# A change to a kernel

A Trainium2 kernel in raw Bass. Each change is traced through the code before it is run; then its result is given, and at the end why.

## The inputs

From the reference program:

~~~python
kernel_name = 'mk_seq_preln_d1_jaxref_r4_e4cb5b'
~~~

The reference program's inputs, by name, type and shape:

~~~text
L0_attn_x: float32 [8, 1024, 256]
L0_attn_ln1_g: float32 [256]
L0_attn_ln1_b: float32 [256]
L0_attn_ln2_g: float32 [256]
L0_attn_ln2_b: float32 [256]
L0_attn_Wr: float32 [256, 256]
L0_attn_Ww: float32 [256, 256]
L0_attn_Wk: float32 [256, 256]
L0_attn_Wv: float32 [256, 256]
L0_attn_Wo: float32 [256, 256]
L0_attn_time_decay: float32 [256]
L0_attn_time_first: float32 [256]
L0_attn_Wkey: float32 [1024, 256]
L0_attn_Wval: float32 [256, 1024]
L0_attn_Wrec: float32 [256, 256]
L0_ffn_expert_sel: float32 [32, 256]
L0_ffn_keys: float32 [32, 256, 128]
L0_ffn_values: float32 [32, 128, 256]
~~~

## The kernel

This version passes the check below. Parts that the changes do not touch are left out, as marked.

~~~python
from contextlib import ExitStack
import numpy as np
import concourse.bass as bass
from concourse import mybir
F32 = mybir.dt.float32
F32R = mybir.dt.float32r
BF16 = mybir.dt.bfloat16
U32 = mybir.dt.uint32
I32 = mybir.dt.int32
ALU = mybir.AluOpType
ACT = mybir.ActivationFunctionType
AX_X = mybir.AxisListType.X
P = 128
LN_EPS = 1e-5
WKV_EPS = 1e-8
B, S, D, F = 8, 1024, 256, 1024
E, DE, TOPK = 32, 128, 4
N = B * S
TILE = 512
NT = N // TILE
J = TILE // P
KD = D // P
KF = F // P
assert S == 2 * TILE and D == 256
ROW = D + TOPK
BLOCK = 256
SUB = BLOCK // P
MAIN = N - TILE
LIST = MAIN + BLOCK
OVERFLOW = E * LIST
EMPTY = OVERFLOW + TOPK * TILE
LIST_ROWS = EMPTY + BLOCK
assert (TOPK + 1) * (MAIN - TILE + 1) > MAIN * TOPK
RING = 8
UNIT = P
EARLY = ((N - TILE) * TOPK - E * (UNIT - 1)) // UNIT // (SUB * RING) * RING
UNITS = -(-((N * TOPK - E) // UNIT + E) // (SUB * RING)) * SUB * RING
# ... lines 38 to 43 stand in the diff
LOADS = 8
ROUND_FIRST = 6
FILLS = 4
FILL_SP = 16
FILL_RINGS = (E - FILL_SP) // FILLS
HEAD = SUB * RING
assert FILL_SP == FILLS * FILL_RINGS and HEAD <= EARLY * SUB
LIST_ENDS, PLANNED = 1, 2
LATE_Y = RING // 2 * SUB * D
EXPERT_WORDS = RING * SUB * D + RING // 2 * SUB * (2 * KD * DE + ROW + 2 * KD * P + 2 * P) + SUB * TOPK + RING * SUB
RESID_PIECES = 4
RESID_PIECE = N // P // RESID_PIECES
RESID_AHEAD = 2
PART = E // LOADS
SPACED = 2 * OUT_ROWS
C_IDENT, C_TRI, C_EXPERT, C_LIST, C_OUTROW, C_BLOCK = 0, 128, 256, 288, 320, 336
C_END = C_BLOCK + UNITS
def after(eng, sem, count):
    if isinstance(count, int) and count <= 0:
        return
    eng.wait_ge(sem, count)
def program(nc, x, w_time, w_out, w_rec, w_key, w_val, ln_params, decay_in, sel_in, expert_in,
            consts_in, out, lists, expert_rows, residual):
    with ExitStack() as whole:
        def sem(name):
            return whole.enter_context(nc.semaphore(name))
        def keep(name, shape, dt=F32):
            return whole.enter_context(nc.sbuf_tensor(name, shape, dt))
        consts = keep("consts", [P, C_END])
        gates = keep("gates", [P, N // P, TOPK])
        list_end = keep("list_end", [P, E])
        count = keep("count", [P, E])
        full = keep("full", [P, E])
        zeros = keep("zeros", [P, ROW])
# ... lines 78 to 92 left out
        plan_row = keep("plan_row", [P, UNITS], I32)
        plan_mark = keep("plan_mark", [P, UNITS])
        fill_row = keep("fill_row", [P, E], I32)
        plan_ready, plan_read = sem("plan_ready"), sem("plan_read")
        rows_odd = keep("rows_odd", [P, J, ROW])
        slot = keep("slot", [P, 2, J * TOPK], U32)
        experts_at = nc.sbuf_base
        plan_scratch_at, experts_end = experts_at + LATE_Y * 4, experts_at + EXPERT_WORDS * 4
        experts_split, filled, last_scattered, area_cleared = (
            sem(n) for n in ("experts_split", "filled", "last_scattered", "area_cleared"))
        scattered = [sem(f"scattered_{h}") for h in ("even", "odd")]
# ... lines 104 to 109 left out
        with ExitStack() as combine:
            summing = combine_phase(nc, combine, sem, locals())
            with nc.Block() as block:
                @block.sync
                def _(sp):
# ... lines 115 to 118 left out
                def _(pe):
# ... lines 120 to 123 left out
                def _(act):
# ... lines 125 to 128 left out
                def _(dve):
# ... lines 130 to 133 left out
                def _(pool):
# ... lines 135 to 140 left out
def mix_phase(nc, mix, sem, g):
    x, out = g["x"], g["out"]
    consts, gates, list_end, zeros = g["consts"], g["gates"], g["list_end"], g["zeros"]
    count, full = g["count"], g["full"]
    ones_bf, tri_bf, ident = g["ones_bf"], g["tri_bf"], g["ident"]
    residual, lists = g["residual"], g["lists"]
    values_hi, experts_lo, experts_raw = g["values_hi"], g["experts_lo"], g["experts_raw"]
    plan_ready, resid, resid_loaded = g["plan_ready"], g["resid"], g["resid_loaded"]
    plan_read = g["plan_read"]
    plan_expert, plan_row, plan_mark, fill_row = (g[n] for n in ("plan_expert", "plan_row", "plan_mark",
                                                                 "fill_row"))
    slot, scattered, last_scattered, filled, area_cleared, experts_split = (
        g[n] for n in ("slot", "scattered", "last_scattered", "filled", "area_cleared", "experts_split"))
# ... lines 154 to 205 left out
    xp = sb("xp", [P, 2, J, D])
# ... lines 207 to 227 left out
    chosen = sb("chosen", [P, J * TOPK, E])
    mask = sb("mask", [P, J, E], BF16)
    place = sb("place", [P, J, E])
    slot_f = sb("slot_f", [P, J * TOPK])
    out_row = sb("out_row", [P, J, TOPK])
    expert = sb("expert", [P, J, TOPK])
# ... lines 234 to 266 left out
    x1_stored = per("x1_stored_even x1_stored_odd")
# ... lines 268 to 277 left out
        y_ready, xp_ready, xn2_ready, xn2t_ready, klo_ready, cm_ready, x1_ready, x3_ready = per(
            "xn1_ready xn1t_ready ku_ready ev_ready den_ready num_ready carry_ready rden_ready "
            "thn_ready "
            "y_ready xp_ready xn2_ready xn2t_ready klo_ready cm_ready x1_ready x3_ready")
# ... lines 282 to 297 left out
    def landed(eng, sems, p, pair, back, each=1):
        after(eng, sems[(p - back) % 2], 16 * each * (pair + (p - back) // 2 + 1))
    STEPS = NT + 3
    OUTPUTS_AT, RANKS_AT, ROUTE_AT, ROUTE_LATE, YLOW_AT = 4, 5, 3, 4, 6
    def stages(t):
        if not isinstance(t, int):
            return True, True, True, True, True
        return t < NT, 1 <= t <= NT, 2 <= t <= NT + 1, t + 1 < NT, 3 <= t <= NT + 2
    def run(eng, step):
        for t in range(4):
            step(t, t % 2, t // 2)
        with eng.Fori(2, NT // 2 - 1) as pair:
            step(2 * pair, 0, pair)
            step(2 * pair + 1, 1, pair)
        for t in range(NT - 2, STEPS):
# ... lines 313 to 315 left out
    def on_sync(sp):
        sp.dma_start(x_sb[:, 0], x[0:TILE, :].rearrange("(j p) d -> p j d", p=P)).then_inc(x_loaded[0], 16)
        for name, to, source in (("decay", decay[:], "decay_in"), ("ln", ln[:], "ln_params"),
                                 ("t", raw_t[:], "w_time"), ("consts", consts[:], "consts_in"),
                                 ("o", raw_o[:], "w_out"), ("k", raw_k[:], "w_key"),
                                 ("r", raw_r[:], "w_rec"), ("v", raw_v[:], "w_val"),
                                 ("sel", sel[:], "sel_in")):
# ... lines 323 to 327 left out
        for row in range(OVERFLOW, LIST_ROWS, UNIT):
            sp.dma_start(lists[row:row + UNIT, :], zeros[:]).then_inc(area_cleared, 16)
        def step(t, p, pair):
            has_t, has_u, has_v, has_next, _ = stages(t)
            if has_next and not (isinstance(t, int) and t == 0):
                after(sp, xx_ready, t)
                sp.dma_start(x_sb[:, 1 - p], x[bass.ds((t + 1) * TILE, TILE), :]
                             .rearrange("(j p) d -> p j d", p=P)).then_inc(x_loaded[1 - p], 16)
            if has_v:
                after(sp, x1_ready, t - 1)
                sp.dma_start(residual[bass.ds((t - 2) * TILE, TILE), :]
                             .rearrange("(j p) d -> p j d", p=P), xp[:, p]).then_inc(x1_stored[p], 16)
            if isinstance(t, int) and t == NT:
                sp.wait_ge(o_ready, NT)
                sp.wait_ge(xp_ready, NT)
                sp.wait_ge(t2_ready, 2 * NT)
                for n in range(LOADS):
                    sp.dma_start(experts_raw[:, part(n), :], g["expert_in"][:, part(n), :]
                                 ).then_inc(experts_loaded[n], 16)
        run(sp, step)
        for stored in x1_stored:
            sp.wait_ge(stored, 16 * NT // 2)
        sp.wait_ge(val_ready, NT)
        for n in range(RESID_AHEAD):
            load_resid(sp, resid, residual, resid_loaded[0], n)
    def on_tensor(pe):
# ... lines 354 to 366 left out
        def t1(tile, q):
            after(pe, xn1_ready, tile + 1)
            after(pe, xn2t_ready, 2 * tile - 2)
            for k in range(KD):
                transposes(TR, xn1[:, q], k, t1_ready)
        def step(t, p, pair):
            has_t, has_u, has_v, has_next, _ = stages(t)
            U, V = t - 1, t - 2
            opening, closing = (isinstance(t, int) and t == n for n in (NT - 1, NT))
# ... lines 376 to 383 left out
            def branch_transposes():
                if has_v:
# ... lines 386 to 388 left out
                    for j in range(J):
                        for m in range(KD):
                            at = (j % 2) * D + m * P
                            mm = pe.transpose(ps[:, MISC + j // 2, at:at + P], th_c[:, m, j * P:(j + 1) * P], ident)
# ... lines 393 to 410 left out
            if has_t:
                for m in range(8):
                    if isinstance(t, int) and t == 1 and m < 2:
                        continue
                    if m == 0:
                        after(pe, xn1t_ready, 2 * t + 2)
                        after(pe, kr_ready, KF * (t - 1) - 1)
                        after(pe, rank_used, t - 2)
                    elif m == 1:
                        after(pe, kr_ready, KF * (t - 1))
# ... lines 421 to 445 left out
            def key(m):
# ... lines 447 to 450 left out
                if m < 2:
                    if has_t:
                        pe.wait_ge(ku_ready, 2 * t + m + 1)
                    elif m == 0:
                        after(pe, kr_ready, KF * U - 1)
                        pe.wait_ge(rank_used, V)
                    else:
                        after(pe, kr_ready, KF * U)
# ... lines 459 to 466 left out
            if has_v:
                after(pe, x3_ready, V + 1)
# ... lines 469 to 474 left out
            if has_u:
# ... lines 476 to 478 left out
                after(pe, x1_ready, U)
# ... lines 480 to 561 left out
    def plan_sums(pe):
        pe.wait_ge(plan_counts, 1)
        for n, lhs in enumerate((ones_bf[0:PARTS, :], spread[:, 0, :])):
# ... lines 565 to 568 left out
    def on_scalar(act):
# ... lines 570 to 579 left out
        def step(t, p, pair):
            has_t, has_u, has_v, has_next, _ = stages(t)
            U, V = t - 1, t - 2
            last = isinstance(t, int) and V == NT - 1
            opening = isinstance(t, int) and t == NT - 1
# ... lines 585 to 633 left out
            def square(m):
                if has_u:
                    act.wait_ge(kr_ready, KF * U + m + 1)
                    after(act, klo_ready, KF * U + m + 1 - KRING)
                    act.activation(ksq[:, m % KRING, :], kr[:, m % KRING, :], ACT.Square).then_inc(ksq_ready, 1)
                    act.activation(k_hi[:, m, :], kr[:, m % KRING, :], ACT.Square).then_inc(khi_ready, 1)
            def exponentials():
                if has_v:
                    act.wait_ge(logits_ready, V + 1)
                    after(act, mask_ready, V)
# ... lines 644 to 664 left out
            if has_v:
                landed(act, scattered, p, pair, 4, J * TOPK)
# ... lines 667 to 675 left out
            if has_next and not (isinstance(t, int) and t == 0):
                after(act, xp_ready, t)
                ln_apply(0, xn1[:, 1 - p], x_sb[:, 1 - p], t + 1, xn1_ready)
            if has_t:
                exponentials()
            square(3)
            if not has_t:
                exponentials()
            relu(7)
            if has_u:
                for m in range(KD):
                    act.wait_ge(rec_ready, KD * U + m + 1)
                    if isinstance(t, int) and U == 0 and m == 0:
                        act.wait_ge(setup_v, 5)
                    ins = act.activation(th_c[:, m, :], ps[:, MISC + m, :], ACT.Tanh, scale=0.5,
                                         bias=rec_bias[:, m:m + 1])
                ins.then_inc(thc_ready, 1)
            if opening:
                y_high()
            if has_next:
                hi1(t + 1)
            square(4)
            square(5)
            if not opening:
                y_high()
            square(6)
            square(7)
            if isinstance(t, int) and t == 0:
                for n, (hi, raw) in enumerate(((wk_hi, raw_k), (wr_hi, raw_r), (wv_hi, raw_v))):
                    act.wait_ge(folded, n + 1)
                    act.activation(hi[:], raw[:], ACT.Copy).then_inc(split_hi, 1)
        def round_experts(first, end):
            act.wait_ge(val_ready, NT)
            for n in range(first, end):
                act.wait_ge(experts_loaded[n], 16)
# ... lines 711 to 716 stand in the diff
    def on_vector(dve):
        def settled(s, n):
            settled_on(dve, s, n)
        def ln_stats(n, src, tile):
            after(dve, rs_ready[n], tile)
            for j in range(J):
                ins = dve.bn_stats(stats[:, n, j, :], src[:, j, :])
            ins.then_inc(stats_ready[n], 1)
        def ln_aggr(n, tile):
            settled(stats_ready[n], tile + 1)
            for j in range(J):
                ins = dve.bn_aggr(mv[:, n, j, :], stats[:, n, j, :])
            ins.then_inc(mv_ready[n], 1)
        def lo1(tile):
            for k in range(KD):
                dve.wait_ge(hi1_ready, 2 * tile + k + 1)
                dve.tensor_tensor(xn1t_lo[:, k, :], ps[:, TR + k, :], xn1t_hi[:, k, :].bitcast(F32),
                                  ALU.subtract).then_inc(xn1t_ready, 1)
        def split(hi, lo, raw, n):
            dve.wait_ge(split_hi, n + 1)
            dve.tensor_tensor(lo[:], raw[:], hi[:].bitcast(F32),
                              ALU.subtract).then_inc(split_lo, 1)
        def split_experts(first, end):
            for n in range(first, end):
                dve.wait_ge(experts_rounded, n + 1)
                dve.tensor_tensor(experts_lo[:, part(n), KD * DE:], experts_raw[:, part(n), KD * DE:],
                                  values_hi[:, part(n), :].bitcast(F32),
                                  ALU.subtract).then_inc(experts_split, 1)
        SPLIT_FIRST = 6
        def split_last(dve):
            split_experts(SPLIT_FIRST, LOADS)
        def first_norm_stats(tile, q):
            ln_stats(0, x_sb[:, q], tile)
            ln_aggr(0, tile)
        def step(t, p, pair):
            has_t, has_u, has_v, has_next, _ = stages(t)
            U, V = t - 1, t - 2
            opening, closing = (isinstance(t, int) and t == n for n in (NT - 1, NT))
            if isinstance(t, int) and t == 0:
# ... lines 756 to 758 left out
                dve.memset(zeros[:], 0.0).then_inc(setup_v, 1)
# ... lines 760 to 778 left out
                dve.tensor_copy(out_row[:], consts[:, C_OUTROW:C_OUTROW + J * TOPK]
# ... lines 780 to 802 left out
            if has_u:
                dve.wait_ge(o_ready, U + 1)
                landed(dve, x1_stored, p, pair, 3)
                after(dve, x3_ready, U - 1)
# ... lines 807 to 838 left out
            if isinstance(t, int) and V == NT - 1:
                overflow_homes()
                plan_head()
                dve.wait_ge(rs_ready[2], NT)
# ... lines 843 to 917 left out
        def route(t, p, pair, V):
# ... lines 919 to 930 left out
            dve.tensor_copy(gates[:, bass.ds(V * J, J), :], top8[:, :, 0:TOPK])
            after_route(3)
            dve.tensor_copy(expert[:], top8_at[:, :, 0:TOPK]).then_inc(route_step, 1)
            after_route(4)
            landed(dve, scattered, p, pair, 4, J * TOPK)
# ... lines 936 to 938 left out
            dve.tensor_scalar(out_row[:], out_row[:], float(TILE * TOPK), None, ALU.add)
            after(dve, placed_ready, V)
            dve.tensor_tensor(
                chosen[:].rearrange("p (j k) e -> p j k e", j=J),
                consts[:, C_EXPERT:C_EXPERT + E].unsqueeze(1).unsqueeze(1).broadcast_to([P, J, TOPK, E]),
                expert[:].unsqueeze(3).broadcast_to([P, J, TOPK, E]),
# ... lines 945 to 949 left out
        def route_slots(t, p, pair, V):
# ... lines 951 to 957 left out
            if isinstance(t, int) and V == NT - 1:
                overflow()
            elif isinstance(V, int) and V >= NT - 3:
                dve.wait_ge(place_ready, V + 1)
                dve.tensor_tensor(chosen[:].rearrange("p (j k) e -> p j k e", j=J),
                                  chosen[:].rearrange("p (j k) e -> p j k e", j=J),
                                  place[:].unsqueeze(2).broadcast_to([P, J, TOPK, E]),
# ... lines 965 to 968 left out
            landed(dve, scattered, p, pair, 4, J * TOPK)
            dve.tensor_copy(slot[:, p, :], slot_f[:]).then_inc(slot_ready, 1)
            if isinstance(t, int) and V == NT - 1:
# ... lines 972 to 980 left out
        def overflow_homes():
            first = consts[:, C_LIST:C_LIST + E]
            dve.wait_ge(rank_used, NT - 1)
# ... lines 984 to 986 left out
            chained_over(dve.tensor_tensor_scan(full_before[:], zeros[:, 0:E], full[:], 0.0, ALU.add, ALU.add))
            chained_over(dve.tensor_tensor(full_before[:], full_before[:], full[:], ALU.subtract))
            chained_over(dve.tensor_scalar(shift[:], full_before[:], float(TILE), float(OVERFLOW - MAIN),
# ... lines 990 to 992 left out
            chained_over(dve.tensor_scalar(blocks_i[:], blocks_i[:], UNIT.bit_length() - 1, None,
# ... lines 994 to 997 left out
            dve.tensor_copy(full_late[:, 0:E], zeros[:, 0:E])
            chained_over(dve.tensor_copy(full_late[:, E:PARTS], full[:]))
        def overflow():
            dve.wait_ge(place_ready, NT)
# ... lines 1002 to 1007 left out
            dve.tensor_tensor(chosen[:].rearrange("p (j k) e -> p j k e", j=J),
                              chosen[:].rearrange("p (j k) e -> p j k e", j=J),
                              place[:].unsqueeze(2).broadcast_to([P, J, TOPK, E]),
                              ALU.mult).then_inc(placed_ready, 1)
        def list_ends():
            first = consts[:, C_LIST:C_LIST + E]
            dve.wait_ge(rank_used, NT)
            chained_over(dve.tensor_tensor(count[:], list_end[:], first, ALU.subtract))
            chained_over(dve.tensor_scalar(upto[:], count[:], float(MAIN), None, ALU.min))
            dve.tensor_tensor(fill_row[:], upto[:], first, ALU.add).then_inc(plan_ready, 1)
# ... lines 1018 to 1022 left out
        def plan_head():
            passing = chosen[:, 0:HEAD, :]
            at = [P, HEAD, E]
            unit = consts[:, C_BLOCK:C_BLOCK + HEAD]
            dve.wait_ge(slot_ready, NT - 1)
            chained(dve.tensor_tensor_scan(upto[:], zeros[:, 0:E], early[:], 0.0, ALU.add, ALU.add))
            chained(dve.tensor_tensor(passing, unit.unsqueeze(2).broadcast_to(at),
                                      upto[:].unsqueeze(1).broadcast_to(at), ALU.is_ge))
# ... lines 1031 to 1033 left out
            chained(dve.tensor_tensor(passing, passing, upto[:].unsqueeze(1).broadcast_to(at), ALU.mult))
# ... lines 1035 to 1037 left out
            chained(dve.scalar_tensor_tensor(plan_row[:, 0:HEAD], head_first[:], float(UNIT), slot_f[:],
                                             ALU.mult, ALU.add))
        def plan_begin(dve):
            dve.wait_ge(plan_ready, LIST_ENDS)
            chained(dve.tensor_scalar(blocks_i[:], count[:], float(UNIT - 1), None, ALU.add))
            chained(dve.tensor_scalar(blocks_i[:], blocks_i[:], UNIT.bit_length() - 1, None,
# ... lines 1044 to 1048 left out
            chained(dve.tensor_tensor_scan(units_upto[:], zeros[:, 0:PARTS], units[:], 0.0, ALU.add, ALU.add))
            for c, row in enumerate((units_upto, offset, full_late)):
                chained(dve.tensor_tensor(diag[:, c, :], row[0:PARTS, :], ident[0:PARTS, 0:PARTS], ALU.mult))
# ... lines 1052 to 1065 left out
        def plan_experts(dve):
# ... lines 1067 to 1070 left out
            chained(dve.scalar_tensor_tensor(pr[:], pb[:], float(UNIT), pt[:], ALU.mult, ALU.add))
        def plan_rows(dve):
            chained(dve.scalar_tensor_tensor(pt[:], pf[:], float(TILE), pt[:], ALU.mult, ALU.subtract))
            chained(dve.tensor_scalar(pt[:], pt[:], float(OVERFLOW - MAIN), None, ALU.add))
            chained(dve.scalar_tensor_tensor(pt[:], pb[:], float(MAIN // UNIT), pt[:], ALU.is_ge, ALU.mult))
# ... lines 1076 to 1078 left out
            dve.tensor_tensor(plan_row[:, HEAD:UNITS], pr[:], pt[:], ALU.add).then_inc(plan_ready, 1)
        run(dve, step)
        plan.extend((split_last, plan_begin, plan_counted, plan_experts, plan_rows))
    def on_gpsimd(pool):
# ... lines 1083 to 1094 left out
        def ln0_scale(tile, q):
# ... lines 1096 to 1110 left out
            after(pool, xp_ready, tile - 1)
# ... lines 1112 to 1119 left out
        def scatter(t, q, first, last):
            if not stages(t)[4]:
                return
            if first == 0:
                if isinstance(t, int) and t == NT + 2:
                    pool.wait_ge(area_cleared, 16 * (LIST_ROWS - OVERFLOW) // UNIT)
                settled_on(pool, slot_ready, t - 2)
            for n in range(first, last):
                pool.indirect_dma_start(
                    lists, bass.IndirectOffsetOnAxis(ap=slot[:, q, n:n + 1], axis=0),
                    rows[q][:, n // TOPK, :], None).then_inc(
                        last_scattered if isinstance(t, int) and t == NT + 2 else scattered[q], 16)
        def step(t, p, pair):
            has_t, has_u, has_v, has_next, _ = stages(t)
            U, V = t - 1, t - 2
            if isinstance(t, int) and t == 0:
                ln0_scale(t, 0)
            opening, closing, ending = (isinstance(t, int) and t == n for n in (NT - 1, NT, NT + 1))
            def places(tile):
                pool.wait_ge(place_ready, tile + 1)
                pool.tensor_tensor(chosen[:].rearrange("p (j k) e -> p j k e", j=J),
                                   chosen[:].rearrange("p (j k) e -> p j k e", j=J),
                                   place[:].unsqueeze(2).broadcast_to([P, J, TOPK, E]),
                                   ALU.mult).then_inc(placed_ready, 1)
            if has_u:
                ln_scale(1, U)
                if isinstance(t, int) and U == 0:
                    split(1, wr_hi, wr_lo, raw_r)
                    split(2, wv_hi, wv_lo, raw_v)
            ahead = 4 if ending else 2
            scatter(t, 1 - p, 0, ahead)
            if has_u:
                pool.wait_ge(xn2_ready, J * (U + 1))
                pool.tensor_tensor(xp[:, 1 - p], xp[:, 1 - p], x_sb[:, 1 - p], ALU.add).then_inc(xx_ready, 1)
            if has_v:
                if not isinstance(V, int) or V > 0:
                    settled_on(pool, x3_ready, V)
                ln_scale(2, V)
            scatter(t, 1 - p, ahead, 6)
            if has_next:
                ln0_scale(t + 1, 1 - p)
            scatter(t, 1 - p, 6, 8)
            if has_t:
                for m in range(KD):
                    pool.wait_ge(thn_ready, 2 * t + m + 1)
                    pool.wait_ge(rden_ready, 2 * t + m + 1)
                    pool.tensor_tensor(th_r[:, m, :], th_r[:, m, :], u[:, m, :],
                                       ALU.mult).then_inc(yprod_ready, 1)
            scatter(t, 1 - p, 8, 16)
            if isinstance(t, int) and t == 0:
                split(0, wk_hi, wk_lo, raw_k)
            if has_v and not opening and not (isinstance(V, int) and V >= NT - 3):
                places(V)
        run(pool, step)
    return on_sync, on_tensor, on_scalar, on_vector, on_gpsimd, plan_sums, plan
def expert_phase(nc, scope, sem, g):
    ident, plan_ready = g["ident"], g["plan_ready"]
    plan_expert, plan_row, plan_mark = g["plan_expert"], g["plan_row"], g["plan_mark"]
    lists, expert_rows = g["lists"], g["expert_rows"]
    scattered, last_scattered, filled, area_cleared, experts_split = (
        g[n] for n in ("scattered", "last_scattered", "filled", "area_cleared", "experts_split"))
    fill_row, zeros = g["fill_row"], g["zeros"]
# ... lines 1182 to 1184 left out
    def sems(name, n):
        return [sem(f"{name}_{i}") for i in range(n)]
    values_hi, experts_lo, experts_raw = g["values_hi"], g["experts_lo"], g["experts_raw"]
    plan_read, (plan_sums, plan) = g["plan_read"], g["mixing"][5:]
    SLOTS = RING // 2
# ... lines 1190 to 1192 left out
    keys = sb("keys", [P, SLOTS, SUB, 2, KD * DE], F32R)
    xr = sb("xr", [P, SLOTS, SUB, ROW])
    xt_hi, xt_lo = (sb(f"xt_{h}", [P, SLOTS, KD, BLOCK], F32R) for h in ("hi", "lo"))
    h_hi, h_lo = (sb(f"h_{h}", [P, SLOTS, BLOCK], F32R) for h in ("hi", "lo"))
    mark = sb("mark", [P, SUB, TOPK])
# ... lines 1198 to 1200 left out
    XT, H, Y = 0, SLOTS, SLOTS + HBANKS
    rows_loaded = sems("rows_loaded", SLOTS)
    sent, pe_step = g["sent"], g["pe_step"]
    (keyhi_ready, keylo_ready, xhi_ready, x_ready, hhi_ready, h_ready, ycopy_ready, mark_ready,
     dest_ready) = (sem(n) for n in ("keyhi_ready keylo_ready xhi_ready x_ready hhi_ready "
                                     "h_ready ycopy_ready mark_ready dest_ready").split())
    def loop(eng, step, drain=0):
        with eng.Fori(1, NSTEPS // RING) as ring:
            for r in range(RING):
                step(RING * ring + r, r, ring)
        for i in range(NSTEPS, NSTEPS + drain):
            step(i, i % RING, i // RING)
    def raw_keys(e):
        return experts_raw[:, bass.ds(e, 1), 0:KD * DE].rearrange("p a w -> p (a w)")
    def of_units(eng, table, step, top):
        _, values = nc.values_load_multi_w_load_instructions(
            table[0:1, bass.ds(step * SUB, SUB)], engines=(eng.engine,), min_val=0, max_val=top,
            skip_runtime_bounds_check_because="make_plan writes all of the table, bounded, ahead of plan_ready")
        return values
    def enters(i):
        return not isinstance(i, int) or i < NSTEPS
    def lagging(i, lag):
        return not isinstance(i, int) or lag <= i < NSTEPS + lag
    def settled_on(eng, s, n, also=None):
        if isinstance(n, int):
            eng.wait_ge(s, n)
            if also:
                eng.wait_ge(also, n)
        else:
            with eng.register() as value:
                eng.reg_mov(value, n)
                eng.wait_ge(plan_ready, 1)
                eng.wait_ge(s, value)
                if also:
                    eng.wait_ge(also, value)
    def fill(eng, first):
        _, at = nc.values_load_multi_w_load_instructions(
            fill_row[0:1, first:first + FILLS], engines=(eng.engine,), min_val=0, max_val=OVERFLOW - UNIT)
# ... lines 1239 to 1268 stand in the diff
    def on_tensor(pe):
        def step(i, r, ring):
            if lagging(i, Y_LAG):
                b, q = i - Y_LAG, (r - Y_LAG) % SLOTS
                experts = of_units(pe, plan_expert, b, E - 1)
                pe.wait_ge(h_ready, b + 1)
                after(pe, ycopy_ready, b - YBANKS + 1)
                for s, e in enumerate(experts):
                    v_hi = values_hi[:, bass.ds(e, 1), :].rearrange("p a w -> p (a w)")
                    v_lo = experts_lo[:, bass.ds(e, 1), KD * DE:].rearrange("p a w -> p (a w)")
                    cols = ps[:, Y + q % YBANKS, s * D:(s + 1) * D]
                    c = slice(s * P, (s + 1) * P)
                    pe.matmul(cols, h_hi[:, q, c], v_hi, start=True, stop=False)
                    pe.matmul(cols, h_hi[:, q, c], v_lo, start=False, stop=False)
                    mm = pe.matmul(cols, h_lo[:, q, c], v_hi, start=False, stop=True)
            if enters(i):
                pe.wait_ge(rows_loaded[r % SLOTS], 16 * SUB * (2 * ring + r // SLOTS + 1))
                for k in range(KD):
                    for s in range(SUB):
                        mm = pe.transpose(ps[:, XT + r % SLOTS, k * BLOCK + s * P:k * BLOCK + (s + 1) * P],
                                          xr[:, r % SLOTS, s, k * P:(k + 1) * P], ident)
            if lagging(i, H_LAG):
                b, q = i - H_LAG, (r - H_LAG) % SLOTS
                pe.wait_ge(keylo_ready, b + 1)
                pe.wait_ge(x_ready, b + 1)
                after(pe, h_ready, b - HBANKS + 1)
                for s in range(SUB):
                    c = slice(s * P, (s + 1) * P)
                    n = 0
                    for k in range(KD):
                        for half, m in ((0, xt_hi), (0, xt_lo), (1, xt_hi)):
                            mm = pe.matmul(ps[:, H + q % HBANKS, c],
                                           keys[:, q, s, half, k * DE:(k + 1) * DE],
                                           m[:, q, k, c], start=n == 0, stop=n == 3 * KD - 1)
                            n += 1
            mm.then_inc(pe_step, 1)
        pe.wait_ge(plan_ready, LIST_ENDS)
        for i in range(RING):
            if i == 2:
                plan_sums(pe)
            if i == Y_LAG:
                pe.wait_ge(plan_read, 1)
                pe.wait_ge(experts_split, LOADS)
            step(i, i, 0)
# ... lines 1313 to 1325 stand in the diff
                for s, e in enumerate(experts):
                    ins = act.activation(keys[:, q, s, 0, :], raw_keys(e), ACT.Copy)
                ins.then_inc(keyhi_ready, 1)
                act.wait_ge(pe_step, i + 1)
                act.activation(xt_hi[:, q].rearrange("p k b -> p (k b)"), ps[:, XT + q, :],
                               ACT.Copy).then_inc(xhi_ready, 1)
            if lagging(i, H_LAG):
                b, q = i - H_LAG, (r - H_LAG) % SLOTS
                act.wait_ge(pe_step, b + H_LAG + 1)
                act.activation(h_hi[:, q, :], ps[:, H + q % HBANKS, 0:BLOCK], ACT.Relu).then_inc(hhi_ready, 1)
            if lagging(i, Y_LAG):
                b, q = i - Y_LAG, (r - Y_LAG) % RING
                act.wait_ge(pe_step, b + Y_LAG + 1)
# ... lines 1339 to 1354 stand in the diff
        expert = {}
        def step(i, r, ring):
            if lagging(i, K_LAG):
                b, q = i - K_LAG, (r - K_LAG) % SLOTS
                if r == 0:
                    expert[b % RING if isinstance(b, int) else RING - 1] = of_units(dve, plan_expert, b, E - 1)
                dve.wait_ge(keyhi_ready, b + 1)
                for s, e in enumerate(expert[(r - K_LAG) % RING]):
                    ins = dve.tensor_tensor(keys[:, q, s, 1, :], raw_keys(e), keys[:, q, s, 0, :].bitcast(F32),
                                            ALU.subtract)
                ins.then_inc(keylo_ready, 1)
            if enters(i):
                q = r % SLOTS
                dve.wait_ge(rows_loaded[r % SLOTS], 16 * SUB * (2 * ring + r // SLOTS + 1))
                after(dve, dest_ready, i)
                dve.tensor_tensor(mark[:], xr[:, q, :, D:ROW],
                                  plan_mark[:, bass.ds(i * SUB, SUB)].unsqueeze(2).broadcast_to([P, SUB, TOPK]),
                                  ALU.subtract).then_inc(mark_ready, 1)
                dve.wait_ge(xhi_ready, i + 1)
                dve.tensor_tensor(xt_lo[:, q].rearrange("p k b -> p (k b)"), ps[:, XT + q, :],
                                  xt_hi[:, q].rearrange("p k b -> p (k b)").bitcast(F32),
                                  ALU.subtract).then_inc(x_ready, 1)
                if r < RING - 1:
                    expert[r] = of_units(dve, plan_expert, i, E - 1)
            if lagging(i, H_LAG):
                b, q = i - H_LAG, (r - H_LAG) % SLOTS
                dve.wait_ge(hhi_ready, b + 1)
                dve.scalar_tensor_tensor(h_lo[:, q, :], ps[:, H + q % HBANKS, 0:BLOCK], 0.0,
                                         h_hi[:, q, :].bitcast(F32), ALU.max, ALU.subtract
                                         ).then_inc(h_ready, 1)
            if enters(i):
                after(dve, sent[r], 16 * SUB * ring)
                dve.wait_ge(mark_ready, i + 1)
                dve.tensor_reduce(dest[:, r, :], mark[:], AX_X, ALU.min,
                                  apply_absolute_value=True).then_inc(dest_ready, 1)
# ... lines 1390 to 1396 left out
        dve.wait_ge(plan_ready, PLANNED)
        loop(dve, step, drain=H_LAG)
    def on_gpsimd(pool):
        def step(i, r, ring):
            settled_on(pool, ycopy_ready, i + 1, dest_ready)
            for s in range(SUB):
                pool.indirect_dma_start(
                    expert_rows, bass.IndirectOffsetOnAxis(ap=dest[:, r, s:s + 1], axis=0), y[:, r, s, :],
                    None, bounds_check=OUT_ROWS - 1, oob_is_err=False).then_inc(sent[r], 16)
# ... lines 1406 to 1408 left out
        pool.wait_ge(last_scattered, 16 * J * TOPK)
        for r in range(RING):
            pool.wait_ge(sent[r], 16 * SUB * NSTEPS // RING)
    return on_sync, on_tensor, on_scalar, on_vector, on_gpsimd
def combine_phase(nc, scope, sem, g):
# ... lines 1414 to 1418 left out
    ye = scope.enter_context(nc.sbuf_tensor("ye", [P, DEPTH, GROUPS, TOPK, D], F32))
    ye_loaded = [sem(f"ye_loaded_{r}") for r in range(DEPTH)]
    stored = sem("stored")
    sum_step, diag_ready, pair_ready = (sem(n) for n in ("sum_step", "diag_ready", "pair_ready"))
    ident = g["ident"]
    ALONE, PAIR = 2, TOPK - 2
# ... lines 1425 to 1430 left out
    def loop(eng, step):
        for i in range(DEPTH):
            step(i, i, 0)
        with eng.Fori(1, STEPS // DEPTH) as ring:
            for r in range(DEPTH):
                step(DEPTH * ring + r, r, ring)
    def on_sync(sp):
        def step(i, r, ring):
            tokens = GROUPS * P
            after(sp, sum_step, ADDS * (i - DEPTH + 1))
            sp.dma_start(ye[:, r], expert_rows[bass.ds(i * (tokens * TOPK), tokens * TOPK), :]
                         .rearrange("(g p k) d -> p g k d", p=P, k=TOPK)).then_inc(ye_loaded[r], 16)
        for r in range(RING):
            sp.wait_ge(sent[r], 16 * SUB * NSTEPS // RING)
        loop(sp, step)
    def on_vector(dve):
        def step(i, r, ring):
            if r == 0:
                first = isinstance(ring, int) and ring == 0
                dve.wait_ge(resid_loaded[not first], 16 * (RESID_AHEAD if first else RESID_PIECES - RESID_AHEAD))
            dve.wait_ge(ye_loaded[r], 16 * (ring + 1))
            for k in range(ALONE + 1):
                if k == ALONE:
                    dve.wait_ge(pair_ready, i + 1)
                for j in range(GROUPS):
                    if k > 0:
                        dve.wait_ge(sum_step, ADDS * i + (k - 1) * GROUPS + j + 1)
                    acc = resid[:, bass.ds(i * GROUPS + j, 1), :].rearrange("p a d -> p (a d)")
                    if k < ALONE:
                        dve.scalar_tensor_tensor(
                            acc, ye[:, r, j, k, :],
                            gates[:, bass.ds(i * GROUPS + j, 1), k:k + 1].rearrange("p a b -> p (a b)"),
                            acc, ALU.mult, ALU.add).then_inc(sum_step, 1)
                    else:
                        dve.tensor_tensor(acc, ps[:, r % BANKS, j * D:(j + 1) * D], acc,
                                          ALU.add).then_inc(sum_step, 1)
        loop(dve, step)
    def on_tensor(pe):
        def step(i, r, ring):
            pe.wait_ge(diag_ready, i + 1)
            pe.wait_ge(ye_loaded[r], 16 * (ring + 1))
            after(pe, sum_step, ADDS * (i - BANKS + 1))
            for j in range(GROUPS):
                for n in range(PAIR):
                    mm = pe.matmul(ps[:, r % BANKS, j * D:(j + 1) * D], diag[:, r % DIAGS, j, n, :],
                                   ye[:, r, j, ALONE + n, :], start=n == 0, stop=n == PAIR - 1)
            mm.then_inc(pair_ready, 1)
        loop(pe, step)
    def on_scalar(act):
        def diagonals(i, r):
            after(act, pair_ready, i - DIAGS + 1)
            for j in range(GROUPS):
                for n in range(PAIR):
                    ins = act.activation(
                        diag[:, r % DIAGS, j, n, :], ident, ACT.Copy,
                        scale=gates[:, bass.ds(i * GROUPS + j, 1), ALONE + n:ALONE + n + 1]
                        .rearrange("p a b -> p (a b)"))
            ins.then_inc(diag_ready, 1)
        def step(i, r, ring):
            diagonals(i, r)
            if isinstance(i, int) and i == 0:
                return
            store(i - 1, (r - 1) % DEPTH, ring if r else ring - 1)
        def store(i, r, ring):
            act.wait_ge(sum_step, ADDS * (i + 1))
            act.dma_start(out[bass.ds(i * (GROUPS * P), GROUPS * P), :].rearrange("(g p) d -> p g d", p=P),
                          resid[:, bass.ds(i * GROUPS, GROUPS), :]).then_inc(stored, 16)
# ... lines 1498 to 1500 left out
        act.wait_ge(stored, 16 * STEPS)
    return on_sync, on_tensor, on_scalar, on_vector
def kernel(**inputs):
# ... lines 1504 to 1508 left out
    consts = np.zeros((P, C_END), np.float32)
# ... lines 1510 to 1514 left out
    consts[:, C_OUTROW:C_OUTROW + J * TOPK] = ((np.arange(J)[None, :, None] * P + p[:, None, None]) * TOPK
                                              + np.arange(TOPK) + SPACED).reshape(P, -1)
# ... lines 1517 to 1533 left out
    for name, v in laid.items():
        arrays[f"in_{name}"] = np.ascontiguousarray(v)
        args[name] = nc.dram_tensor(f"in_{name}", v.shape, mybir.dt.from_np(v.dtype), kind="ExternalInput").ap()
    args["out"] = nc.dram_tensor("out_dram", (N, D), F32, kind="ExternalOutput").ap()
    args["lists"] = nc.dram_tensor("lists", (LIST_ROWS, ROW), F32, kind="Internal").ap()
    args["expert_rows"] = nc.dram_tensor("expert_rows", (N * TOPK, D), F32, kind="Internal").ap()
    args["residual"] = nc.dram_tensor("residual", (N, D), F32, kind="Internal").ap()
# ... lines 1541 to 1543 left out
~~~

## The check

Each version is built for the chip and then run in the instruction-level simulator with its race detector on. The run must end, and the outputs must be finite and agree with the reference within bounds. A version can fail by a data race, a semaphore race, a deadlock, NaN or inf, wrong values, a read of memory that it has not written, or a refusal by the build. The simulator fills memory that was never written with NaN and refuses most reads of bytes that still belong to an earlier tile. The race detector takes semaphore waits and drains, with what follows from them, as order. Queue order serves between TensorE's matmuls and transposes, except in the row-tile case below; on another engine it does not order a compute instruction's write after an earlier compute instruction's read, whatever the distance. It also counts as data races, when nothing orders them, two engines on one PSUM bank and 32-partition quadrant, reads included; two matmuls from different row tiles of one tiling mode into one bank and quadrant; and two Pool instructions in which different Q7 cores both read or both write the same 16 partitions, the cores being counted from each operand's start partition. A wait on an engine's compute instruction covers its earlier compute instructions. Most reads of SBUF or PSUM bytes last written under another tensor's name are refused, padding included.

## Change 1, to the kernel above

~~~diff
--- before.py
+++ after.py
@@ -38,6 +38,7 @@
 NSTEPS = UNITS // SUB
 K_LAG, H_LAG, Y_LAG = 1, 2, 4
 LAST_STEP = NSTEPS + Y_LAG
+ROWS_AHEAD = 2
 NBLOCKS = UNITS
 OUT_ROWS = N * TOPK
 W = KD * DE + D
@@ -711,6 +712,8 @@
                 act.activation(values_hi[:, part(n), :], experts_raw[:, part(n), KD * DE:],
                                ACT.Copy).then_inc(experts_rounded, 1)
         run(act, step)
+        for stored in x1_stored:
+            act.wait_ge(stored, 16 * NT // 2)
     over_step = sem("over_step")
     place_summed = sem("place_summed")
     plan = []
@@ -1239,30 +1242,10 @@
         for row in at:
             eng.dma_start(lists[bass.ds(row, UNIT), :], zeros[:]).then_inc(filled, 16)
     def on_sync(sp):
-        def step(i, r, ring):
-            at = of_units(sp, plan_row, i, LIST_ROWS - UNIT)
-            after(sp, x_ready, i - SLOTS + 1)
-            for s, row in enumerate(at):
-                sp.dma_start(xr[:, r % SLOTS, s, :], lists[bass.ds(row, UNIT), :]
-                             ).then_inc(rows_loaded[r % SLOTS], 16)
         sp.wait_ge(plan_ready, LIST_ENDS)
-        sp.wait_ge(scattered[0], 16 * NT // 2 * J * TOPK)
-        sp.wait_ge(scattered[1], 16 * (NT // 2 - 1) * J * TOPK)
-        for i in range(FILL_RINGS * RING):
-            if i == RING:
-                sp.wait_ge(plan_ready, PLANNED)
-            step(i, i % RING, i // RING)
-            if i % RING == RING - 1:
-                fill(sp, i // RING * FILLS)
-        with sp.Fori(FILL_RINGS, EARLY // RING) as ring:
-            for r in range(RING):
-                step(RING * ring + r, r, ring)
-        sp.wait_ge(last_scattered, 16 * J * TOPK)
-        sp.wait_ge(filled, 16 * E)
-        sp.wait_ge(area_cleared, 16 * (LIST_ROWS - OVERFLOW) // UNIT)
-        with sp.Fori(EARLY // RING, NSTEPS // RING) as ring:
-            for r in range(RING):
-                step(RING * ring + r, r, ring)
+        for n in range(E // FILLS):
+            after(sp, x_ready, RING // 2 * n)
+            fill(sp, n * FILLS)
         sp.wait_ge(pe_step, LAST_STEP)
         for n in range(RESID_AHEAD, RESID_PIECES):
             load_resid(sp, resid, residual, resid_loaded[1], n)
@@ -1313,13 +1296,7 @@
         pe.wait_ge(plan_ready, PLANNED)
         loop(pe, step, drain=Y_LAG)
     def on_scalar(act):
-        ends = []
         def step(i, r, ring):
-            fills = isinstance(i, int) and i < FILL_RINGS * RING
-            if fills and r == 0:
-                e = FILL_SP + i // RING * FILLS
-                _, ends[:] = nc.values_load_multi_w_load_instructions(
-                    fill_row[0:1, e:e + FILLS], engines=(act.engine,), min_val=0, max_val=OVERFLOW - UNIT)
             if enters(i):
                 q = r % SLOTS
                 experts = of_units(act, plan_expert, i, E - 1)
@@ -1339,16 +1316,35 @@
                 after(act, sent[q], 16 * SUB * (ring if r >= Y_LAG else ring - 1))
                 act.activation(y[:, q].rearrange("p s d -> p (s d)"), ps[:, Y + q % YBANKS, :],
                                ACT.Copy).then_inc(ycopy_ready, 1)
-            if fills and r % (RING // FILLS) == 1:
-                act.dma_start(lists[bass.ds(ends[r // (RING // FILLS)], UNIT), :], zeros[:]).then_inc(filled, 16)
+        def load_rows(i, r, ring):
+            after(act, x_ready, i - SLOTS + 1)
+            for s, row in enumerate(of_units(act, plan_row, i, LIST_ROWS - UNIT)):
+                act.dma_start(xr[:, r % SLOTS, s, :], lists[bass.ds(row, UNIT), :]
+                              ).then_inc(rows_loaded[r % SLOTS], 16)
+        def ring_of(i, r, ring):
+            if i == RING - ROWS_AHEAD if isinstance(i, int) else False:
+                act.wait_ge(plan_ready, PLANNED)
+            step(i, r, ring)
+            if not isinstance(i, int) or i + ROWS_AHEAD < NSTEPS:
+                load_rows(i + ROWS_AHEAD, (r + ROWS_AHEAD) % RING, ring + (r + ROWS_AHEAD) // RING)
         act.wait_ge(plan_ready, LIST_ENDS)
-        for i in range(FILL_RINGS * RING):
-            if i == RING:
-                act.wait_ge(plan_ready, PLANNED)
-            step(i, i % RING, i // RING)
-        with act.Fori(FILL_RINGS, NSTEPS // RING) as ring:
+        act.wait_ge(scattered[0], 16 * NT // 2 * J * TOPK)
+        act.wait_ge(scattered[1], 16 * (NT // 2 - 1) * J * TOPK)
+        for i in range(ROWS_AHEAD):
+            load_rows(i, i, 0)
+        for i in range(RING):
+            ring_of(i, i, 0)
+        with act.Fori(1, EARLY // RING - 1) as ring:
             for r in range(RING):
-                step(RING * ring + r, r, ring)
+                ring_of(RING * ring + r, r, ring)
+        act.wait_ge(last_scattered, 16 * J * TOPK)
+        act.wait_ge(filled, 16 * E)
+        act.wait_ge(area_cleared, 16 * (LIST_ROWS - OVERFLOW) // UNIT)
+        with act.Fori(EARLY // RING - 1, NSTEPS // RING - 1) as ring:
+            for r in range(RING):
+                ring_of(RING * ring + r, r, ring)
+        for i in range(NSTEPS - RING, NSTEPS):
+            ring_of(i, i % RING, i // RING)
         for i in range(NSTEPS, NSTEPS + Y_LAG):
             step(i, i % RING, i // RING)
     def on_vector(dve):
~~~

### Trace

1. Hunks in order.
 - `ROWS_AHEAD = 2` is a new constant.
 - After `run(act, step)` in the mix phase, act gains two waits on `x1_stored`, 16 * NT // 2 = 128 each.
 - Expert-phase SP loses its row loads, its `scattered`, `PLANNED`, `last_scattered`, `filled` and `area_cleared` waits. It keeps `LIST_ENDS` and now issues all fills, eight calls of four, paced by `x_ready`.
 - Act loses its fills (`ends`) and gains `load_rows` and `ring_of`, which write `xr` and raise `rows_loaded`. The removed waits reappear there, and the loops are split differently.

2. Constants. N = 8192, NT = 16, MAIN = 7680, LIST = 7936, OVERFLOW = 253952. EARLY = (30720 - 4064)//128 = 208, //16 = 13, *8 = 104 steps. UNITS = 18 * 16 = 288, so NSTEPS = 144 and there are 18 rings. SLOTS = 4, HEAD = 16 units, i.e. steps 0 to 7.

3. Are all rows loaded once, on the right slot? The prologue loads 0 and 1. Steps 0..7 load 2..9. `act.Fori(1, 12)` runs steps 8..95 and loads 10..97. `act.Fori(12, 17)` runs 96..135 and loads 98..137. The epilogue 136..143 loads 138..143 and stops by `i + ROWS_AHEAD < NSTEPS`. That makes 144. For r = 6 the load gets r = 0 and ring + 1, which matches step i + 2.

4. Can a load overwrite `xr` in use? Load i + 2 waits `x_ready` for i + 2 - 3 = i - 1, so step i - 2, the previous holder of slot (i + 2) % 4, has finished its `xt_lo` on DVE. The `mark` read of `xr` precedes it on DVE and is covered by the same wait. The PE transposes are covered through `dve.wait_ge(xhi_ready, i + 1)` and `act.wait_ge(pe_step, i + 1)`. Load 4 is the first with a real wait, `x_ready` >= 1, issued after step 2. No reuse is early.

5. Can `rows_loaded` mix increments? Two DMAs of one step give 32. The same slot's next pair is issued only after `x_ready` shows that DVE and PE passed their waits at the earlier total. Each wait is for a full total, so a partial count cannot meet it.

6. Does act lock against itself? Step i needs PE step i, which needs row i, loaded after act step i - 2. The load after step i waits for DVE step i - 2, which needs `xhi_ready` i - 1 and `keyhi_ready` from act steps already issued. DVE's `sent[r]` for step i - 2 needs block i - 10, whose `ycopy_ready` came at act step i - 6. Every dependence points backward.

7. `PLANNED` now stands before act step 6; earlier act took it before step 8. DVE raises it in `plan_rows`. If DVE ran `plan_rows` only after its step 6, that step would need `xhi_ready` 7 from act step 6, and the two would lock. DVE's placement is in lines left out. What is printed: PE runs `plan_sums` at i == 2, and waits `plan_read` at i == 4. So `plan_begin` must precede what DVE needs from PE step 2, and `plan_counted` what it needs from PE step 4. `plan_experts` and `plan_rows` follow those in the list. Placement after DVE steps 3 to 5 is compatible with act's wait; only a placement later than step 5 fails. The printed lines show no such placement, so the suspicion stays a residual risk.

8. Are plan values read before they are written? Loads up to 7 use units below 16, written by `plan_head` on DVE ahead of the `fill_row` write that raises `plan_ready`. Load 8 follows act step 6, hence after `PLANNED`. Both are covered.

9. Early and late rows. Only steps below EARLY = 104 may be read before the last tile's scatter. Act reaches load 97 and then waits `last_scattered`, `filled` for 512 and `area_cleared`; loads 98 on come after. This is earlier than required, so safe. The two `scattered` waits, 2048 and 1792, precede load 0 on act.

10. Fills on SP. 8 * 4 = 32 fills raise `filled` to 512, act's amount. The largest pacing wait is `x_ready` 28, reached long before act stops at step 96, so act's `filled` wait can end.

11. Fills against scatters: the first fill now has no `scattered` wait before it. Fill rows begin at first + min(count, MAIN) and span 128, below the list's 7936 rows. Scattered rows of every tile lie below that end or at OVERFLOW and above. The fills likewise ran unordered with the last tile's scatters before. The bytes are disjoint. Early reads cover full units below the end, disjoint from fills too. `zeros` is set in the first mix step and SP already used it in the `area_cleared` stores.

12. Who used the bytes of `xr` before? If `xp` lies there, it was read by the SP stores to `residual`; `x1_stored` at 128 on each parity, now on act, covers these. SP's other mix waits (`o_ready`, `xp_ready`, `t2_ready`, `val_ready` among them) no longer precede the loads by program order. `plan_ready` from DVE comes after the last route, which consumes the later results (`rank_used` NT, `place_ready` NT), and act's rounding waits `val_ready` NT. Even-tile scatter reads are covered by `scattered[0]`; the last tile uses `rows_odd`, kept outside. The exact overlaps are in lines left out.

13. Legality. The Trainium skill's DMA page gives SP and ACT as the HWDGE issuers, so plain fp32 row copies from act are legal; act issued register-addressed stores before. The unrolled act code shrinks from 32 steps to 16, while each step loads two more values.

14. SP's tail still waits `pe_step` 148 before loading `resid`; PE's steps imply all row loads landed.

15. Weighing: no printed line shows a fault. The riskiest new access is act's DMA into `xr`, closed by `after(act, x_ready, i - SLOTS + 1)` for reuse. The residual doubt is the earlier `PLANNED` wait, which would be a deadlock. The forecast is a pass.

Verdict before the run: it passes the check (chance of passing: 75 in 100).

### Result

The version passed the check. It also gave the right result on a Trainium2 chip.

## Why change 1 passed

A near version failed with a data race:

~~~text
RaceCondition: Single-core race (core 0)
WRITE(keys) without proper synchronization with prior op READ(xp) that updates x1_stored_odd to 128, but this WRITE only waited on x1_stored_odd >= 112. The prior op is SDMA packets on HWDGE queue of SP (qSPDynamicHW) engines 0,1,2,3,4,5,6,7,8,9,10,11,12,13,14,15 (#66 on engine 0).
Prior Instruction I-199 :  SP DMACopy wait:S[x1_ready]>=16 out=[dt.float32@residual_set+1966080:[[256, 128], [32768, 4], [1, 256]]] in=[dt.float32@xp_set+1024:[[2048, 128], [256, 4], [1, 256]]] queue=qSPDynamicHW mode=Copy oob_is_err=True cce_op=AluOpType.bypass single_packet=False ant_dge_precooked=True  update:S[x1_stored_odd]+=16
[cut]
~~~

From that version to this one:

~~~diff
--- before.py
+++ after.py
@@ -713,4 +713,6 @@
                                ACT.Copy).then_inc(experts_rounded, 1)
         run(act, step)
+        for stored in x1_stored:
+            act.wait_ge(stored, 16 * NT // 2)
     over_step = sem("over_step")
     place_summed = sem("place_summed")
~~~

The weakest place is the first expert-phase writes over bytes that SP's stores of `xp` may still be reading. In the kernel before the change, SP waited for both `x1_stored` semaphores at 128 and then loaded rows. PE's `rows_loaded` wait and act's `pe_step` wait carried that order on to act's later `keys` writes. The change moves the row loads to act, so the chain no longer passes through SP's waits.

The added `act.wait_ge(stored, 16 * NT // 2)` restores the order. The near version differs only by lacking that loop. Its message pairs a write of `keys` with the odd `xp` store, which raises the semaphore to 128 while the writer knew only 112. The 112 matches DVE's `landed(dve, x1_stored, p, pair, 3)` at t = 16: 16 * (8 - 2 + 1) = 112. It likely reaches act through `plan_ready`. The last odd store is issued at t = 17, after that.

The message, as far as it is printed, names no writing instruction; act's `ACT.Copy` into `keys` is the likely one, and the slot is not printed. The deciding rule comes from the code and the message: a wait for 112 does not cover the eighth store. The skill's DMA page agrees that only the full count shows completion. A chip run of the near version: not run.

The trace in hindsight. Step 12 decided it: it asks who used the bytes before and closes on "`x1_stored` at 128 on each parity, now on act". It asked this only for `xr`; the near run shows that `keys` lies over `xp`, and the same line protects it.



Steps 7, 8 and 12 rested partly on left-out lines: where DVE calls `plan_rows`, where `list_ends` runs, and the buffer overlaps. The pass settles the doubt of step 7 in the simulator: act's earlier `PLANNED` wait does not lock. The chip run, which gave the right result, shows no hang there either.

To carry over. When DMA issue moves from one queue to another, list the waits that stood before it on the old queue and check every buffer, not only the DMA's target, whose first write was ordered through them.
